# Second phase reworked: one 512-column neighbour matmul per block, degrees counted on the Vector engine, the tile epilogue split over three engines, and the projection steps reordered

A Trainium2 kernel in raw Bass, reviewed for correctness before it was run.

## The reference

~~~python
import numpy as np
import jax
import jax.numpy as jnp
def _softmax(x, axis=-1):
    return jax.nn.softmax(x, axis=axis)
def _gelu(x):
    return jax.nn.gelu(x, approximate=True)
def _silu(x):
    return jax.nn.silu(x)
def _sigmoid(x):
    return jax.nn.sigmoid(x)
def _layernorm(x, axis=-1, eps=1e-05):
    m = jnp.mean(x, axis=axis, keepdims=True)
    v = jnp.var(x, axis=axis, keepdims=True)
    return (x - m) / jnp.sqrt(v + eps)
def _scatter_add(tgt, idx, src, axis=0):
    return tgt.at[idx].add(src)
def _segment_sum(src, seg, n):
    return jax.ops.segment_sum(src, seg, n)
kernel_name = 'mk_adj_preln_d1_adj_r2_3eb7bd'
def setup_inputs(seed: int=0):
    np.random.seed(seed)
    _w = jnp.asarray
    def _rec_inputs():
        import jax
        import jax.numpy as jnp
        _gk = jax.random.key(seed)
        x = -0.0002928 + 1 * jax.random.normal(jax.random.fold_in(_gk, 1), (4096, 256), jnp.float32)
        _w = (1.0 + jnp.arange(4096, dtype=jnp.float32)) ** (-0.5)
        _w = _w / _w.mean()
        _pij = jnp.clip(0.000976562 * _w[:, None] * _w[None, :], 0.0, 1.0)
        _a = jax.random.uniform(jax.random.fold_in(_gk, 2), (4096, 4096)) < _pij
        adj = _a.astype(jnp.int32)
        return (x, adj)
    x, adj = _rec_inputs()
    def _L0_gnn_setup():
        import jax, jax.numpy as jnp
        import numpy as np
        N, D_IN, D_OUT = (4096, 256, 256)
        key = jax.random.key(seed)
        ks = jax.random.split(key, 8)
        scale_in = 1.0 / np.sqrt(D_IN)
        scale_cat = 1.0 / np.sqrt(2 * D_OUT)
        return {'x': jax.random.normal(ks[0], (N, D_IN), dtype=jnp.float32), 'adj': jax.random.randint(ks[1], (N, N), 0, 2, dtype=jnp.int32), 'W_self': jax.random.uniform(ks[2], (D_IN, D_OUT), jnp.float32, -scale_in, scale_in), 'b_self': jax.random.uniform(ks[3], (D_OUT,), jnp.float32, -scale_in, scale_in), 'W_nb': jax.random.uniform(ks[4], (D_IN, D_OUT), jnp.float32, -scale_in, scale_in), 'b_nb': jax.random.uniform(ks[5], (D_OUT,), jnp.float32, -scale_in, scale_in), 'W_comb': jax.random.uniform(ks[6], (2 * D_OUT, D_OUT), jnp.float32, -scale_cat, scale_cat), 'b_comb': jax.random.uniform(ks[7], (D_OUT,), jnp.float32, -scale_cat, scale_cat)}
    _L0_gnn_all = _L0_gnn_setup()
    _L0_gnn_in = {k: v for k, v in _L0_gnn_all.items() if k in ('W_self', 'b_self', 'W_nb', 'b_nb', 'W_comb', 'b_comb')}
    del _L0_gnn_all
    return {'x': x, 'adj': adj, 'L0_gnn_W_self': _L0_gnn_in['W_self'], 'L0_gnn_b_self': _L0_gnn_in['b_self'], 'L0_gnn_W_nb': _L0_gnn_in['W_nb'], 'L0_gnn_b_nb': _L0_gnn_in['b_nb'], 'L0_gnn_W_comb': _L0_gnn_in['W_comb'], 'L0_gnn_b_comb': _L0_gnn_in['b_comb']}
def reference(x, adj, L0_gnn_W_self, L0_gnn_b_self, L0_gnn_W_nb, L0_gnn_b_nb, L0_gnn_W_comb, L0_gnn_b_comb):
    import jax
    import jax.numpy as jnp
    def _L0_gnn_ref(x, adj, W_self, b_self, W_nb, b_nb, W_comb, b_comb):
        import jax, jax.numpy as jnp
        import numpy as np
        N, D_IN, D_OUT = (4096, 256, 256)
        mask = (adj > 0).astype(x.dtype)
        deg = jnp.sum(mask, axis=1, keepdims=True)
        agg = mask @ x / jnp.maximum(deg, 1.0)
        self_f = x @ W_self + b_self
        nb_f = agg @ W_nb + b_nb
        combined = jnp.concatenate([self_f, nb_f], axis=-1)
        out = combined @ W_comb + b_comb
        return jax.nn.relu(out)
    h = jnp.maximum(_layernorm(x, axis=-1), 0.0)
    x = x + _L0_gnn_ref(h, adj, L0_gnn_W_self, L0_gnn_b_self, L0_gnn_W_nb, L0_gnn_b_nb, L0_gnn_W_comb, L0_gnn_b_comb)
    return x
_drawn_inputs = setup_inputs
def setup_inputs(seed=0):
    import zlib
    import numpy as np
    out = dict(_drawn_inputs(seed))
    spreads = {}
    factors = {'L0_gnn_b_self': 5.977, 'L0_gnn_b_nb': 5.284, 'L0_gnn_b_comb': 3.14}
    for name, (base, spread) in spreads.items():
        noise = np.random.default_rng([zlib.crc32(name.encode()), seed]).standard_normal(out[name].shape)
        drawn = base * np.exp(spread * noise) if base else spread * noise
        out[name] = jnp.asarray(drawn.astype(out[name].dtype))
    for name, factor in factors.items():
        out[name] = (out[name] * factor).astype(out[name].dtype)
    return out
~~~

## The kernel before

This version passed the check below.

~~~python
from contextlib import ExitStack
import concourse.bass as bass
from concourse import mybir
ALU = mybir.AluOpType
ACT = mybir.ActivationFunctionType
F32 = mybir.dt.float32
F16 = mybir.dt.float16
I32 = mybir.dt.int32
P = 128
EPS = 1e-5
LIMIT = 1024.0
MAGNITUDE = 0x7FFFFFFF
EXPONENT = 0x7F800000
INVERSE = 254 << 23
TINY = 1e-30
GROUP = 4
BODY = 8
MASKS = 4
RAWS = 2 * MASKS
Z_BANKS = 4
WARM_UP = 10
def gnn_kernel(nc, x, adj_t, w_self_t, w_nb_t, w_comb, b_hidden, b_comb, out):
    N, D = x.shape
    T = N // P
    KC = D // P
    HALF = T * P // 2
    DW = D + 1
    PITCH = D + 8
    x_dram = x.rearrange("(p t) d -> p t d", p=P)
    out_dram = out.rearrange("(p t) d -> p t d", p=P)
    with ExitStack() as ctx:
        def sb(name, shape, dt):
            return ctx.enter_context(nc.sbuf_tensor(name, shape, dt))
        def psum(name, shape, dt):
            return ctx.enter_context(nc.psum_tensor(name, shape, dt))
        def sem(name):
            return ctx.enter_context(nc.semaphore(name))
        x_sb = sb("x_sb", [P, T, D], F32)
        s_sb = sb("s_sb", [P, T, D], F32)
        z_hi = sb("z_hi", [P, T, PITCH], F16)
        z_lo = sb("z_lo", [P, T, D], F16)
        raw = sb("raw", [P, RAWS, HALF], I32)
        mask = sb("mask", [P, MASKS, 2 * HALF], F16)
        mask_halves = mask[:, :, :].rearrange("p s (e n) -> p (s e) n", e=2)
        w_fold = sb("w_fold", [P, KC, 2 * D], F32)
        unscale = sb("unscale", [P, D], F32)
        bias = sb("bias", [P, D], F32)
        ident = sb("ident", [P, P], F32)
        ones = sb("ones", [P, P], F32)
        h = sb("h", [P, 2, D], F32)
        h_t = sb("h_t", [P, 2, KC, P], F32)
        moments = sb("moments", [P, GROUP, 6], F32)
        mean_sum = sb("mean_sum", [P, GROUP], F32)
        mean_gap = sb("mean_gap", [P, GROUP], F32)
        square_sum = sb("square_sum", [P, GROUP], F32)
        within = sb("within", [P, GROUP], F32)
        between = sb("between", [P, GROUP], F32)
        var_eps = sb("var_eps", [P, GROUP], F32)
        std = sb("std", [P, GROUP], F32)
        r0 = sb("r0", [P, GROUP], F32)
        newton_a = sb("newton_a", [P, GROUP], F32)
        newton_b = sb("newton_b", [P, GROUP], F32)
        rstd = sb("rstd", [P, 2, GROUP], F32)
        shift = sb("shift", [P, 2, GROUP], F32)
        deg = sb("deg", [P, 1], F32)
        rdeg = sb("rdeg", [P, 1], F32)
        mean_nb = sb("mean_nb", [P, D], F32)
        pre = sb("pre", [P, D], F32)
        b_cols = sb("b_cols", [P, 2 * KC], F32)
        w_stage = mask[:, MASKS - 1, :].bitcast(F32)
        ws_t = w_stage[:, 0:KC * D].rearrange("p (c n) -> p c n", c=KC)
        wn_t = w_stage[:, KC * D:2 * KC * D].rearrange("p (c n) -> p c n", c=KC)
        wc = w_stage[:, 2 * KC * D:4 * KC * D].rearrange("p (c n) -> p c n", c=2 * KC)
        stage2 = mask[:, MASKS - 2, :].bitcast(F32)
        abs_wn = stage2[:, 0:KC * D].rearrange("p (c n) -> p c n", c=KC)
        b_wide = stage2[:, KC * D:KC * D + 2 * KC * P].rearrange("p (c n) -> p c n", c=2 * KC)
        b_comb_bc = stage2[:, 5 * D:6 * D]
        share = stage2[:, 6 * D:7 * D]
        rescale = stage2[:, 7 * D:8 * D]
        acc = [psum(f"acc{i}", [P, 512], F32) for i in range(2)]
        ps_ht = [psum(f"ps_ht{i}", [P, 512], F32) for i in range(2)]
        ps_zs = [psum(f"ps_zs{i}", [P, 512], F32) for i in range(Z_BANKS)]
        ps_wn, ps_ws = ps_zs[0:KC], ps_zs[KC:2 * KC]
        ps_colsum, ps_bias = acc
        x_landed = [sem(f"x_landed{i}") for i in range(2)]
        wn_landed = sem("wn_landed")
        ws_landed = sem("ws_landed")
        biases_landed = sem("biases_landed")
        early_landed = [sem(f"early_landed{i}") for i in range(2)]
        raw_landed = [sem(f"raw_landed{i}") for i in range(RAWS)]
        ident_zero = sem("ident_zero")
        ident_ready = sem("ident_ready")
        degree_ones_ready = sem("degree_ones_ready")
        ones_ready = sem("ones_ready")
        b_wide_ready = sem("b_wide_ready")
        wn_folded = sem("wn_folded")
        ws_folded = sem("ws_folded")
        ws_ready = sem("ws_ready")
        abs_ready = sem("abs_ready")
        colsum_ready = sem("colsum_ready")
        share_ready = sem("share_ready")
        unscale_ready = sem("unscale_ready")
        rescale_ready = sem("rescale_ready")
        bias_summed = sem("bias_summed")
        bias_ready = sem("bias_ready")
        wn_ready = sem("wn_ready")
        moments_ready = sem("moments_ready")
        sums_ready = sem("sums_ready")
        parts_ready = sem("parts_ready")
        var_ready = sem("var_ready")
        std_ready = sem("std_ready")
        r0_ready = sem("r0_ready")
        newton_a_ready = sem("newton_a_ready")
        newton_b_ready = sem("newton_b_ready")
        rstd_ready = sem("rstd_ready")
        shift_ready = sem("shift_ready")
        h_ready = sem("h_ready")
        ht_in_psum = sem("ht_in_psum")
        ht_ready = sem("ht_ready")
        zs_in_psum = sem("zs_in_psum")
        zs_copied = sem("zs_copied")
        zs_taken = sem("zs_taken")
        bias_added = sem("bias_added")
        converted = sem("converted")
        tile_summed = sem("tile_summed")
        deg_ready = sem("deg_ready")
        rdeg_ready = sem("rdeg_ready")
        acc_taken = sem("acc_taken")
        pre_ready = sem("pre_ready")
        out_ready = sem("out_ready")
        stored = sem("stored")
        def row(tensor, t):
            if isinstance(t, int):
                return tensor[:, t, :]
            return tensor[:, bass.ds(t, 1), :].rearrange("p a n -> p (a n)")
        block = ctx.enter_context(nc.Block())
        @block.sync
        def _(sp):
            def load_x(group):
                tiles = slice(group * GROUP, (group + 1) * GROUP)
                sp.dma_start(x_sb[:, tiles, :], x_dram[:, tiles, :]).then_inc(x_landed[group % 2], 16)
            wc_dram = w_comb.rearrange("(c p) n -> p c n", p=P)
            sp.dma_start(wn_t, w_nb_t.rearrange("(c p) n -> p c n", p=P)).then_inc(wn_landed, 16)
            sp.dma_start(wc[:, KC:2 * KC, :], wc_dram[:, KC:2 * KC, :]).then_inc(wn_landed, 16)
            load_x(0)
            sp.dma_start(b_cols[:, :], b_hidden).then_inc(biases_landed, 16)
            sp.dma_start(b_comb_bc, b_comb.broadcast_to([P, D])).then_inc(biases_landed, 16)
            sp.dma_start(ws_t, w_self_t.rearrange("(c p) n -> p c n", p=P)).then_inc(ws_landed, 16)
            sp.dma_start(wc[:, 0:KC, :], wc_dram[:, 0:KC, :]).then_inc(ws_landed, 16)
            load_x(1)
            for group in range(2, T // GROUP):
                sp.wait_ge(x_landed[group % 2], 16 * (group // 2))
                load_x(group)
            for half in range(RAWS):
                if half >= 2:
                    sp.wait_ge(early_landed[half % 2], 16 * (half // 2))
                sp.dma_start(raw[:, half, :], adj_t[half]).then_inc(early_landed[half % 2], 16)
            with sp.Fori(1, T // MASKS) as turn:
                for slot in range(RAWS):
                    sp.wait_ge(converted, turn * RAWS + (slot + 1 - RAWS))
                    sp.dma_start(raw[:, slot, :],
                                 adj_t[bass.ds(turn * RAWS + slot, 1)].rearrange("a p n -> p (a n)")
                                 ).then_inc(raw_landed[slot], 16)
        @block.gpsimd
        def _(pool):
            nc.gpsimd.memset(ident[:], 0.0).then_inc(ident_zero, 1)
            pool.wait_ge(ident_zero, 1)
            nc.gpsimd.affine_select(out=ident[:], in_=ident[:], compare_op=ALU.not_equal, fill=1.0, base=0,
                                    pattern=[[-1, P]], channel_multiplier=1).then_inc(ident_ready, 1)
            nc.gpsimd.memset(z_hi[:, :, D:DW], 1.0).then_inc(degree_ones_ready, 1)
            pool.wait_ge(ones_ready, 1)
            pool.wait_ge(biases_landed, 2 * 16)
            for c in range(2 * KC):
                last = nc.gpsimd.tensor_scalar(b_wide[:, c, :], ones[:], b_cols[:, c:c + 1], None, ALU.mult)
            last.then_inc(b_wide_ready, 1)
            pool.wait_ge(bias_ready, 1)
            def add_bias(t):
                pool.wait_ge(zs_copied, t + 1)
                nc.gpsimd.tensor_tensor(row(s_sb, t), row(s_sb, t), bias[:], ALU.add).then_inc(bias_added, 1)
            with pool.Fori(0, T) as t:
                add_bias(t)
        @block.scalar
        def _(act):
            def normalise(t, k):
                pair, q = k // GROUP, k % GROUP
                nc.scalar.activation(h[:, k % 2, :], row(x_sb, t), ACT.Relu, bias=shift[:, pair, q:q + 1],
                                     scale=rstd[:, pair, q:q + 1]).then_inc(h_ready, 1)
            def take_ht(t, b):
                act.wait_ge(ht_in_psum, t + 1)
                nc.scalar.copy(h_t[:, b].rearrange("p c n -> p (c n)"), ps_ht[b][:, 0:D]).then_inc(ht_ready, 1)
            def copy_zs(t, b):
                act.wait_ge(zs_in_psum, t + 1)
                nc.scalar.copy(row(z_hi, t)[:, 0:D], ps_zs[b][:, 0:D])
                nc.scalar.copy(row(s_sb, t), ps_zs[b][:, D:2 * D]).then_inc(zs_copied, 1)
            def project(turn):
                peeled = isinstance(turn, int)
                for k in range(BODY):
                    t = turn * BODY + k
                    if k % GROUP == 0:
                        group = turn * (BODY // GROUP) + k // GROUP
                        act.wait_ge(var_ready, group + 1)
                        nc.scalar.activation(std[:], var_eps[:], ACT.Sqrt).then_inc(std_ready, 1)
                        act.wait_ge(shift_ready, group + 1)
                    if not peeled or k >= 2:
                        act.wait_ge(ht_in_psum, t - 1)
                    normalise(t, k)
                    if not peeled or k >= 3:
                        act.wait_ge(zs_in_psum, t - 2)
                    if not peeled or k >= 1:
                        take_ht(t - 1, (k - 1) % 2)
                    if peeled and k == 0:
                        act.wait_ge(ws_folded, 1)
                        for c in range(KC):
                            last = nc.scalar.copy(w_fold[:, c, D:2 * D], ps_ws[c][:, 0:D])
                        last.then_inc(ws_ready, 1)
                    if not peeled or k >= 2:
                        copy_zs(t - 2, (k - 2) % Z_BANKS)
            project(0)
            with act.Fori(1, T // BODY) as turn:
                project(turn)
            act.wait_ge(zs_in_psum, T - 2)
            take_ht(T - 1, 1)
            copy_zs(T - 2, (T - 2) % Z_BANKS)
            copy_zs(T - 1, (T - 1) % Z_BANKS)
            with act.Fori(0, T // MASKS - 1) as turn:
                act.wait_ge(out_ready, (turn + 1) * MASKS)
                act.dma_start(out_dram[:, bass.ds(turn * MASKS, MASKS), :],
                              x_sb[:, bass.ds(turn * MASKS, MASKS), :]).then_inc(stored, 16)
            for t in range(T - MASKS, T):
                act.wait_ge(out_ready, t + 1)
                act.dma_start(out_dram[:, t, :], x_sb[:, t, :]).then_inc(stored, 16)
            act.wait_ge(stored, 16 * (T // MASKS - 1 + MASKS))
        @block.vector
        def _(dve):
            def variance(group):
                for q in range(GROUP):
                    last = nc.vector.bn_stats(moments[:, q, :], row(x_sb, group * GROUP + q))
                last.then_inc(moments_ready, 1)
                dve.wait_ge(moments_ready, group + 1)
                nc.vector.tensor_tensor(mean_sum[:], moments[:, :, 1], moments[:, :, 4], ALU.add)
                nc.vector.tensor_tensor(mean_gap[:], moments[:, :, 1], moments[:, :, 4], ALU.subtract)
                nc.vector.tensor_tensor(square_sum[:], moments[:, :, 2], moments[:, :, 5],
                                        ALU.add).then_inc(sums_ready, 1)
                dve.wait_ge(sums_ready, group + 1)
                nc.vector.tensor_scalar(within[:], square_sum[:], 1.0 / D, EPS, ALU.mult, ALU.add)
                nc.vector.scalar_tensor_tensor(out=between[:], in0=mean_gap[:], scalar=0.25, in1=mean_gap[:],
                                               op0=ALU.mult, op1=ALU.mult).then_inc(parts_ready, 1)
                dve.wait_ge(parts_ready, group + 1)
                nc.vector.tensor_tensor(var_eps[:], within[:], between[:], ALU.add).then_inc(var_ready, 1)
            def normaliser(group, pair, peeled):
                dve.wait_ge(std_ready, group + 1)
                nc.vector.reciprocal(r0[:], std[:]).then_inc(r0_ready, 1)
                dve.wait_ge(r0_ready, group + 1)
                nc.vector.tensor_tensor(newton_a[:], var_eps[:], r0[:], ALU.mult).then_inc(newton_a_ready, 1)
                dve.wait_ge(newton_a_ready, group + 1)
                nc.vector.scalar_tensor_tensor(out=newton_b[:], in0=newton_a[:], scalar=-0.5, in1=r0[:],
                                               op0=ALU.mult, op1=ALU.mult).then_inc(newton_b_ready, 1)
                dve.wait_ge(newton_b_ready, group + 1)
                if not peeled:
                    dve.wait_ge(h_ready, (group - 1) * GROUP)
                nc.vector.scalar_tensor_tensor(out=rstd[:, pair, :], in0=newton_b[:], scalar=1.5, in1=r0[:],
                                               op0=ALU.add, op1=ALU.mult).then_inc(rstd_ready, 1)
                dve.wait_ge(rstd_ready, group + 1)
                nc.vector.scalar_tensor_tensor(out=shift[:, pair, :], in0=mean_sum[:], scalar=-0.5,
                                               in1=rstd[:, pair, :], op0=ALU.mult,
                                               op1=ALU.mult).then_inc(shift_ready, 1)
            def low_part(group):
                for q in range(GROUP):
                    t, b = group * GROUP + q, q % Z_BANKS
                    dve.wait_ge(zs_copied, t + 1)
                    nc.vector.tensor_tensor(row(z_lo, t), ps_zs[b][:, 0:D], row(z_hi, t)[:, 0:D],
                                            ALU.subtract).then_inc(zs_taken, 1)
            def to_mask(half):
                nc.vector.tensor_scalar(row(mask_halves, half), row(raw, half), 0, None,
                                        ALU.is_gt).then_inc(converted, 1)
            nc.vector.memset(ones[:], 1.0).then_inc(ones_ready, 1)
            dve.wait_ge(x_landed[0], 16)
            variance(0)
            dve.wait_ge(wn_folded, 1)
            for c in range(KC):
                last = nc.vector.tensor_scalar(abs_wn[:, c, :].bitcast(I32), ps_wn[c][:, 0:D].bitcast(I32),
                                               MAGNITUDE, None, ALU.bitwise_and)
            last.then_inc(abs_ready, 1)
            normaliser(0, 0, True)
            dve.wait_ge(colsum_ready, 1)
            nc.vector.tensor_scalar(share, ps_colsum[:, 0:D], TINY, 1.0 / LIMIT,
                                    ALU.max, ALU.mult).then_inc(share_ready, 1)
            dve.wait_ge(share_ready, 1)
            nc.vector.tensor_scalar(unscale[:].bitcast(I32), share.bitcast(I32), EXPONENT, None,
                                    ALU.bitwise_and).then_inc(unscale_ready, 1)
            dve.wait_ge(unscale_ready, 1)
            nc.vector.tensor_scalar(rescale.bitcast(I32), unscale[:].bitcast(I32), -1.0, float(INVERSE),
                                    ALU.mult, ALU.add).then_inc(rescale_ready, 1)
            dve.wait_ge(rescale_ready, 1)
            for c in range(KC):
                last = nc.vector.tensor_tensor(w_fold[:, c, 0:D], ps_wn[c][:, 0:D], rescale, ALU.mult)
            last.then_inc(wn_ready, 1)
            dve.wait_ge(bias_summed, 1)
            nc.vector.tensor_tensor(bias[:], ps_bias[:, 0:D], b_comb_bc, ALU.add).then_inc(bias_ready, 1)
            dve.wait_ge(x_landed[1], 16)
            variance(1)
            normaliser(1, 1, True)
            low_part(0)
            dve.wait_ge(early_landed[0], 16)
            to_mask(0)
            with dve.Fori(1, T // BODY) as turn:
                dve.wait_ge(x_landed[0], turn * 16 + 16)
                variance(turn * 2)
                normaliser(turn * 2, 0, False)
                dve.wait_ge(early_landed[1], turn * 16)
                to_mask(turn * 2 - 1)
                low_part(turn * 2 - 1)
                dve.wait_ge(x_landed[1], turn * 16 + 16)
                variance(turn * 2 + 1)
                normaliser(turn * 2 + 1, 1, False)
                dve.wait_ge(early_landed[0], turn * 16 + 16)
                to_mask(turn * 2)
                low_part(turn * 2)
            low_part(T // GROUP - 1)
            dve.wait_ge(early_landed[1], 16 * RAWS // 2)
            to_mask(RAWS - 1)
            dve.wait_ge(bias_added, T)
            def finish(t, b):
                dve.wait_ge(tile_summed, t + 1)
                nc.vector.tensor_scalar(deg[:], acc[b][:, D:DW], 1.0, None, ALU.max).then_inc(deg_ready, 1)
                dve.wait_ge(deg_ready, t + 1)
                nc.vector.reciprocal(rdeg[:], deg[:]).then_inc(rdeg_ready, 1)
                dve.wait_ge(rdeg_ready, t + 1)
                nc.vector.scalar_tensor_tensor(out=mean_nb[:], in0=acc[b][:, 0:D], scalar=rdeg[:], in1=unscale[:],
                                               op0=ALU.mult, op1=ALU.mult).then_inc(acc_taken, 1)
                dve.wait_ge(acc_taken, t + 1)
                nc.vector.tensor_tensor(pre[:], mean_nb[:], row(s_sb, t), ALU.add).then_inc(pre_ready, 1)
                dve.wait_ge(pre_ready, t + 1)
                nc.vector.scalar_tensor_tensor(out=row(x_sb, t), in0=pre[:], scalar=0.0, in1=row(x_sb, t),
                                               op0=ALU.max, op1=ALU.add).then_inc(out_ready, 1)
            with dve.Fori(0, T // MASKS - 1) as turn:
                for k in range(MASKS):
                    finish(turn * MASKS + k, k % 2)
                    for slot in (2 * k, 2 * k + 1):
                        dve.wait_ge(raw_landed[slot], turn * 16 + 16)
                        to_mask(slot)
            for k in range(MASKS):
                finish(T - MASKS + k, k % 2)
        @block.tensor
        def _(pe):
            pe.wait_ge(ones_ready, 1)
            for _ in range(WARM_UP):
                nc.tensor.matmul(ps_bias[:, 0:P], ones[:], ones[:], start=True, stop=True)
            def fold(w_t, offset, target, c):
                for m in range(KC):
                    last = nc.tensor.matmul(target[c][:, 0:D], w_t[:, m, c * P:(c + 1) * P], wc[:, offset + m, :],
                                            start=(m == 0), stop=(m == KC - 1))
                return last
            pe.wait_ge(wn_landed, 2 * 16)
            for c in range(KC):
                last = fold(wn_t, KC, ps_wn, c)
            last.then_inc(wn_folded, 1)
            pe.wait_ge(ws_landed, 2 * 16)
            fold(ws_t, 0, ps_ws, 0)
            pe.wait_ge(abs_ready, 1)
            for c in range(KC):
                last = nc.tensor.matmul(ps_colsum[:, 0:D], ones[:], abs_wn[:, c, :],
                                        start=(c == 0), stop=(c == KC - 1))
            last.then_inc(colsum_ready, 1)
            fold(ws_t, 0, ps_ws, 1).then_inc(ws_folded, 1)
            pe.wait_ge(b_wide_ready, 1)
            for c in range(2 * KC):
                last = nc.tensor.matmul(ps_bias[:, 0:D], b_wide[:, c, :], wc[:, c, :],
                                        start=(c == 0), stop=(c == 2 * KC - 1))
            last.then_inc(bias_summed, 1)
            pe.wait_ge(ident_ready, 1)
            def transpose_h(t, b):
                pe.wait_ge(h_ready, t + 1)
                for c in range(KC):
                    last = nc.tensor.transpose(ps_ht[b][:, c * P:(c + 1) * P], h[:, b, c * P:(c + 1) * P], ident[:])
                last.then_inc(ht_in_psum, 1)
            def products(t, b, bank):
                pe.wait_ge(ht_ready, t + 1)
                for c in range(KC):
                    last = nc.tensor.matmul(ps_zs[bank][:, :], h_t[:, b, c, :], w_fold[:, c, :],
                                            start=(c == 0), stop=(c == KC - 1))
                last.then_inc(zs_in_psum, 1)
            def project(turn):
                peeled = isinstance(turn, int)
                for k in range(BODY):
                    t = turn * BODY + k
                    if not peeled or k >= 2:
                        pe.wait_ge(ht_ready, t - 1)
                    transpose_h(t, k % 2)
                    if peeled and k == 1:
                        pe.wait_ge(wn_ready, 1)
                        pe.wait_ge(ws_ready, 1)
                    if not peeled or k > Z_BANKS:
                        pe.wait_ge(zs_taken, t - Z_BANKS)
                    if not peeled or k >= 1:
                        products(t - 1, (k - 1) % 2, (k - 1) % Z_BANKS)
            project(0)
            with pe.Fori(1, T // BODY) as turn:
                project(turn)
            pe.wait_ge(zs_taken, T - Z_BANKS)
            products(T - 1, 1, (T - 1) % Z_BANKS)
            pe.wait_ge(degree_ones_ready, 1)
            def sum_tile(t, k):
                peeled = isinstance(t, int)
                b = k % 2
                if not peeled or k >= 2:
                    pe.wait_ge(acc_taken, t - 1)
                for j in range(T):
                    if j % (T // 2) == 0:
                        pe.wait_ge(converted, t * 2 + (1 + j // (T // 2)))
                    if peeled and k == 0 and j >= T - GROUP:
                        pe.wait_ge(zs_taken, j + 1)
                    m = mask[:, k, j * P:(j + 1) * P]
                    if j < T - 1:
                        nc.tensor.matmul(acc[b][:, 0:DW], m, z_hi[:, j, 0:DW], start=(j == 0), stop=False)
                        nc.tensor.matmul(acc[b][:, 0:D], m, z_lo[:, j, :], start=False, stop=False)
                    else:
                        nc.tensor.matmul(acc[b][:, 0:D], m, z_lo[:, j, :], start=False, stop=False)
                        nc.tensor.matmul(acc[b][:, 0:DW], m, z_hi[:, j, 0:DW], start=False,
                                         stop=True).then_inc(tile_summed, 1)
            for k in range(MASKS):
                sum_tile(k, k)
            with pe.Fori(1, T // MASKS) as turn:
                for k in range(MASKS):
                    sum_tile(turn * MASKS + k, k)
def kernel(x, adj, L0_gnn_W_self, L0_gnn_b_self, L0_gnn_W_nb, L0_gnn_b_nb, L0_gnn_W_comb, L0_gnn_b_comb):
    import numpy as np
    import concourse.bacc as bacc
    from concourse.bass_utils import run_bass_kernel_spmd
    x, adj = np.asarray(x), np.asarray(adj)
    N, D = x.shape
    T, KC = N // P, D // P
    adj_t = adj.reshape(P, T, P, 2, T // 2).transpose(1, 3, 2, 4, 0).reshape(2 * T, P, N // 2)
    columns = [np.asarray(b).reshape(KC, P).T for b in (L0_gnn_b_self, L0_gnn_b_nb)]
    arrays = {
        "x": x,
        "adj_t": adj_t,
        "w_self_t": np.asarray(L0_gnn_W_self).T,
        "w_nb_t": np.asarray(L0_gnn_W_nb).T,
        "w_comb": np.asarray(L0_gnn_W_comb),
        "b_hidden": np.concatenate(columns, axis=1),
        "b_comb": np.asarray(L0_gnn_b_comb).reshape(1, D),
    }
    arrays = {name: np.ascontiguousarray(a) for name, a in arrays.items()}
    nc = bacc.Bacc("TRN2", target_bir_lowering=False, num_devices=1)
    ins = [nc.dram_tensor(name, a.shape, mybir.dt.from_np(a.dtype), kind="ExternalInput").ap()
           for name, a in arrays.items()]
    out = nc.dram_tensor("out", (N, D), F32, kind="ExternalOutput").ap()
    gnn_kernel(nc, *ins, out)
    return run_bass_kernel_spmd(nc, [arrays], core_ids=[0]).results[0]["out"]
~~~

## The change

The high and low fp16 halves of z now lie side by side, so each mask block needs one 512-column matmul instead of two narrower ones. The degree comes from a tree of fp16 adds over the mask, followed by a one-column matmul against ones. The finishing work of each tile is shared between Vector, Scalar and GpSimd. In the projection, the square root for each group is issued earlier and the low parts are taken at shifted positions, so that engines wait less for one another.

~~~diff
--- before.py
+++ after.py
@@ -14,8 +14,9 @@
 INVERSE = 254 << 23
 TINY = 1e-30
 GROUP = 4
 BODY = 8
+LEVELS = 5
 MASKS = 4
 RAWS = 2 * MASKS
 Z_BANKS = 4
 WARM_UP = 10
@@ -23,10 +24,8 @@
     N, D = x.shape
     T = N // P
     KC = D // P
     HALF = T * P // 2
-    DW = D + 1
-    PITCH = D + 8
     x_dram = x.rearrange("(p t) d -> p t d", p=P)
     out_dram = out.rearrange("(p t) d -> p t d", p=P)
     with ExitStack() as ctx:
         def sb(name, shape, dt):
@@ -36,20 +35,23 @@
         def sem(name):
             return ctx.enter_context(nc.semaphore(name))
         x_sb = sb("x_sb", [P, T, D], F32)
         s_sb = sb("s_sb", [P, T, D], F32)
-        z_hi = sb("z_hi", [P, T, PITCH], F16)
-        z_lo = sb("z_lo", [P, T, D], F16)
+        z = sb("z", [P, T, 2 * D], F16)
         raw = sb("raw", [P, RAWS, HALF], I32)
         mask = sb("mask", [P, MASKS, 2 * HALF], F16)
         mask_halves = mask[:, :, :].rearrange("p s (e n) -> p (s e) n", e=2)
         w_fold = sb("w_fold", [P, KC, 2 * D], F32)
         unscale = sb("unscale", [P, D], F32)
         bias = sb("bias", [P, D], F32)
         ident = sb("ident", [P, P], F32)
         ones = sb("ones", [P, P], F32)
-        h = sb("h", [P, 2, D], F32)
-        h_t = sb("h_t", [P, 2, KC, P], F32)
+        ones_column = sb("ones_column", [P, 1], F16)
+        h_space = sb("h_space", [P, 4, D], F32)
+        h = h_space[:, 0:2, :]
+        h_t = h_space[:, 2:4, :].rearrange("p b (c n) -> p b c n", c=KC)
+        block_sums = h_space[:, :, :].rearrange("p b n -> p (b n)").bitcast(F16)
+        counts = sb("counts", [P, 2, P], F16)
         moments = sb("moments", [P, GROUP, 6], F32)
         mean_sum = sb("mean_sum", [P, GROUP], F32)
         mean_gap = sb("mean_gap", [P, GROUP], F32)
         square_sum = sb("square_sum", [P, GROUP], F32)
@@ -63,9 +65,10 @@
         rstd = sb("rstd", [P, 2, GROUP], F32)
         shift = sb("shift", [P, 2, GROUP], F32)
         deg = sb("deg", [P, 1], F32)
         rdeg = sb("rdeg", [P, 1], F32)
-        mean_nb = sb("mean_nb", [P, D], F32)
+        low_sum = sb("low_sum", [P, D], F32)
+        whole_sum = sb("whole_sum", [P, D], F32)
         pre = sb("pre", [P, D], F32)
         b_cols = sb("b_cols", [P, 2 * KC], F32)
         w_stage = mask[:, MASKS - 1, :].bitcast(F32)
         ws_t = w_stage[:, 0:KC * D].rearrange("p (c n) -> p c n", c=KC)
@@ -81,17 +84,17 @@
         ps_ht = [psum(f"ps_ht{i}", [P, 512], F32) for i in range(2)]
         ps_zs = [psum(f"ps_zs{i}", [P, 512], F32) for i in range(Z_BANKS)]
         ps_wn, ps_ws = ps_zs[0:KC], ps_zs[KC:2 * KC]
         ps_colsum, ps_bias = acc
+        ps_deg = ps_ht
         x_landed = [sem(f"x_landed{i}") for i in range(2)]
         wn_landed = sem("wn_landed")
         ws_landed = sem("ws_landed")
         biases_landed = sem("biases_landed")
         early_landed = [sem(f"early_landed{i}") for i in range(2)]
         raw_landed = [sem(f"raw_landed{i}") for i in range(RAWS)]
         ident_zero = sem("ident_zero")
         ident_ready = sem("ident_ready")
-        degree_ones_ready = sem("degree_ones_ready")
         ones_ready = sem("ones_ready")
         b_wide_ready = sem("b_wide_ready")
         wn_folded = sem("wn_folded")
         ws_folded = sem("ws_folded")
@@ -122,12 +125,16 @@
         zs_taken = sem("zs_taken")
         bias_added = sem("bias_added")
         converted = sem("converted")
         tile_summed = sem("tile_summed")
+        counts_step = [sem(f"counts_step{i}") for i in range(LEVELS)]
         deg_ready = sem("deg_ready")
         rdeg_ready = sem("rdeg_ready")
-        acc_taken = sem("acc_taken")
+        low_sum_ready = sem("low_sum_ready")
+        whole_sum_ready = sem("whole_sum_ready")
+        scaled_ready = sem("scaled_ready")
         pre_ready = sem("pre_ready")
+        relu_ready = sem("relu_ready")
         out_ready = sem("out_ready")
         stored = sem("stored")
         def row(tensor, t):
             if isinstance(t, int):
@@ -166,9 +173,8 @@
             nc.gpsimd.memset(ident[:], 0.0).then_inc(ident_zero, 1)
             pool.wait_ge(ident_zero, 1)
             nc.gpsimd.affine_select(out=ident[:], in_=ident[:], compare_op=ALU.not_equal, fill=1.0, base=0,
                                     pattern=[[-1, P]], channel_multiplier=1).then_inc(ident_ready, 1)
-            nc.gpsimd.memset(z_hi[:, :, D:DW], 1.0).then_inc(degree_ones_ready, 1)
             pool.wait_ge(ones_ready, 1)
             pool.wait_ge(biases_landed, 2 * 16)
             for c in range(2 * KC):
                 last = nc.gpsimd.tensor_scalar(b_wide[:, c, :], ones[:], b_cols[:, c:c + 1], None, ALU.mult)
@@ -178,8 +184,13 @@
                 pool.wait_ge(zs_copied, t + 1)
                 nc.gpsimd.tensor_tensor(row(s_sb, t), row(s_sb, t), bias[:], ALU.add).then_inc(bias_added, 1)
             with pool.Fori(0, T) as t:
                 add_bias(t)
+            with pool.Fori(0, T) as t:
+                pool.wait_ge(scaled_ready, t + 1)
+                nc.gpsimd.tensor_tensor(pre[:], pre[:], row(s_sb, t), ALU.add).then_inc(pre_ready, 1)
+                pool.wait_ge(relu_ready, t + 1)
+                nc.gpsimd.tensor_tensor(row(x_sb, t), row(x_sb, t), pre[:], ALU.add).then_inc(out_ready, 1)
         @block.scalar
         def _(act):
             def normalise(t, k):
                 pair, q = k // GROUP, k % GROUP
@@ -189,45 +200,63 @@
                 act.wait_ge(ht_in_psum, t + 1)
                 nc.scalar.copy(h_t[:, b].rearrange("p c n -> p (c n)"), ps_ht[b][:, 0:D]).then_inc(ht_ready, 1)
             def copy_zs(t, b):
                 act.wait_ge(zs_in_psum, t + 1)
-                nc.scalar.copy(row(z_hi, t)[:, 0:D], ps_zs[b][:, 0:D])
+                nc.scalar.copy(row(z, t)[:, 0:D], ps_zs[b][:, 0:D])
                 nc.scalar.copy(row(s_sb, t), ps_zs[b][:, D:2 * D]).then_inc(zs_copied, 1)
-            def project(turn):
-                peeled = isinstance(turn, int)
-                for k in range(BODY):
-                    t = turn * BODY + k
-                    if k % GROUP == 0:
-                        group = turn * (BODY // GROUP) + k // GROUP
-                        act.wait_ge(var_ready, group + 1)
-                        nc.scalar.activation(std[:], var_eps[:], ACT.Sqrt).then_inc(std_ready, 1)
-                        act.wait_ge(shift_ready, group + 1)
-                    if not peeled or k >= 2:
-                        act.wait_ge(ht_in_psum, t - 1)
-                    normalise(t, k)
-                    if not peeled or k >= 3:
-                        act.wait_ge(zs_in_psum, t - 2)
-                    if not peeled or k >= 1:
-                        take_ht(t - 1, (k - 1) % 2)
-                    if peeled and k == 0:
-                        act.wait_ge(ws_folded, 1)
-                        for c in range(KC):
-                            last = nc.scalar.copy(w_fold[:, c, D:2 * D], ps_ws[c][:, 0:D])
-                        last.then_inc(ws_ready, 1)
-                    if not peeled or k >= 2:
-                        copy_zs(t - 2, (k - 2) % Z_BANKS)
-            project(0)
+            def deviation(group):
+                act.wait_ge(var_ready, group + 1)
+                nc.scalar.activation(std[:], var_eps[:], ACT.Sqrt).then_inc(std_ready, 1)
+            def step(t, k):
+                first = T if not isinstance(t, int) else t
+                if k % GROUP == 0:
+                    act.wait_ge(shift_ready, t + GROUP)
+                if first >= 2:
+                    act.wait_ge(ht_in_psum, t - 1)
+                normalise(t, k)
+                if first >= 3:
+                    act.wait_ge(zs_in_psum, t - 2)
+                if first >= 1:
+                    take_ht(t - 1, (k - 1) % 2)
+                if first >= 2:
+                    copy_zs(t - 2, (k - 2) % Z_BANKS)
+            deviation(0)
+            step(0, 0)
+            act.wait_ge(ws_folded, 1)
+            for c in range(KC):
+                last = nc.scalar.copy(w_fold[:, c, D:2 * D], ps_ws[c][:, 0:D])
+            last.then_inc(ws_ready, 1)
+            step(1, 1)
+            step(2, 2)
+            deviation(1)
+            for t in range(3, BODY - 1):
+                step(t, t)
             with act.Fori(1, T // BODY) as turn:
-                project(turn)
+                deviation(turn * 2)
+                step(turn * BODY - 1, BODY - 1)
+                for k in range(0, 3):
+                    step(turn * BODY + k, k)
+                deviation(turn * 2 + 1)
+                for k in range(3, BODY - 1):
+                    step(turn * BODY + k, k)
+            step(T - 1, BODY - 1)
             act.wait_ge(zs_in_psum, T - 2)
             take_ht(T - 1, 1)
             copy_zs(T - 2, (T - 2) % Z_BANKS)
             copy_zs(T - 1, (T - 1) % Z_BANKS)
+            def finish(t, b):
+                act.wait_ge(tile_summed, t + 1)
+                nc.scalar.copy(low_sum[:], acc[b][:, D:2 * D]).then_inc(low_sum_ready, 1)
+                act.wait_ge(pre_ready, t + 1)
+                nc.scalar.activation(pre[:], pre[:], ACT.Relu).then_inc(relu_ready, 1)
             with act.Fori(0, T // MASKS - 1) as turn:
+                for k in range(MASKS):
+                    finish(turn * MASKS + k, k % 2)
                 act.wait_ge(out_ready, (turn + 1) * MASKS)
                 act.dma_start(out_dram[:, bass.ds(turn * MASKS, MASKS), :],
                               x_sb[:, bass.ds(turn * MASKS, MASKS), :]).then_inc(stored, 16)
             for t in range(T - MASKS, T):
+                finish(t, t % 2)
                 act.wait_ge(out_ready, t + 1)
                 act.dma_start(out_dram[:, t, :], x_sb[:, t, :]).then_inc(stored, 16)
             act.wait_ge(stored, 16 * (T // MASKS - 1 + MASKS))
         @block.vector
@@ -262,18 +291,17 @@
                                                op0=ALU.add, op1=ALU.mult).then_inc(rstd_ready, 1)
                 dve.wait_ge(rstd_ready, group + 1)
                 nc.vector.scalar_tensor_tensor(out=shift[:, pair, :], in0=mean_sum[:], scalar=-0.5,
                                                in1=rstd[:, pair, :], op0=ALU.mult,
-                                               op1=ALU.mult).then_inc(shift_ready, 1)
-            def low_part(group):
-                for q in range(GROUP):
-                    t, b = group * GROUP + q, q % Z_BANKS
-                    dve.wait_ge(zs_copied, t + 1)
-                    nc.vector.tensor_tensor(row(z_lo, t), ps_zs[b][:, 0:D], row(z_hi, t)[:, 0:D],
-                                            ALU.subtract).then_inc(zs_taken, 1)
+                                               op1=ALU.mult).then_inc(shift_ready, GROUP)
+            def low_part(t, b):
+                dve.wait_ge(zs_copied, t + 1)
+                nc.vector.tensor_tensor(row(z, t)[:, D:2 * D], ps_zs[b][:, 0:D], row(z, t)[:, 0:D],
+                                        ALU.subtract).then_inc(zs_taken, 1)
             def to_mask(half):
                 nc.vector.tensor_scalar(row(mask_halves, half), row(raw, half), 0, None,
                                         ALU.is_gt).then_inc(converted, 1)
+            nc.vector.memset(ones_column[:], 1.0)
             nc.vector.memset(ones[:], 1.0).then_inc(ones_ready, 1)
             dve.wait_ge(x_landed[0], 16)
             variance(0)
             dve.wait_ge(wn_folded, 1)
@@ -299,48 +327,74 @@
             nc.vector.tensor_tensor(bias[:], ps_bias[:, 0:D], b_comb_bc, ALU.add).then_inc(bias_ready, 1)
             dve.wait_ge(x_landed[1], 16)
             variance(1)
             normaliser(1, 1, True)
-            low_part(0)
+            for t in range(0, GROUP - 1):
+                low_part(t, t % Z_BANKS)
             dve.wait_ge(early_landed[0], 16)
             to_mask(0)
             with dve.Fori(1, T // BODY) as turn:
                 dve.wait_ge(x_landed[0], turn * 16 + 16)
                 variance(turn * 2)
                 normaliser(turn * 2, 0, False)
                 dve.wait_ge(early_landed[1], turn * 16)
                 to_mask(turn * 2 - 1)
-                low_part(turn * 2 - 1)
+                for t in range(-GROUP - 1, -1):
+                    low_part(turn * BODY + t, t % Z_BANKS)
                 dve.wait_ge(x_landed[1], turn * 16 + 16)
                 variance(turn * 2 + 1)
                 normaliser(turn * 2 + 1, 1, False)
                 dve.wait_ge(early_landed[0], turn * 16 + 16)
                 to_mask(turn * 2)
-                low_part(turn * 2)
-            low_part(T // GROUP - 1)
+                for t in range(-1, GROUP - 1):
+                    low_part(turn * BODY + t, t % Z_BANKS)
+            for t in range(T - GROUP - 1, T):
+                low_part(t, t % Z_BANKS)
             dve.wait_ge(early_landed[1], 16 * RAWS // 2)
             to_mask(RAWS - 1)
-            dve.wait_ge(bias_added, T)
+            def count(t, k):
+                for level in range(LEVELS):
+                    width = HALF >> level
+                    if level == 0:
+                        left, right = mask[:, k, 0:HALF], mask[:, k, HALF:2 * HALF]
+                    else:
+                        dve.wait_ge(counts_step[level - 1], t + 1)
+                        left, right = block_sums[:, 0:width], block_sums[:, width:2 * width]
+                    target = block_sums[:, 0:width] if level < LEVELS - 1 else counts[:, k % 2, :]
+                    nc.vector.tensor_tensor(target, left, right, ALU.add).then_inc(counts_step[level], 1)
             def finish(t, b):
                 dve.wait_ge(tile_summed, t + 1)
-                nc.vector.tensor_scalar(deg[:], acc[b][:, D:DW], 1.0, None, ALU.max).then_inc(deg_ready, 1)
+                nc.vector.tensor_scalar(deg[:], ps_deg[b][:, 0:1], 1.0, None, ALU.max).then_inc(deg_ready, 1)
+                dve.wait_ge(low_sum_ready, t + 1)
+                nc.vector.tensor_tensor(whole_sum[:], acc[b][:, 0:D], low_sum[:], ALU.add).then_inc(whole_sum_ready, 1)
                 dve.wait_ge(deg_ready, t + 1)
                 nc.vector.reciprocal(rdeg[:], deg[:]).then_inc(rdeg_ready, 1)
                 dve.wait_ge(rdeg_ready, t + 1)
-                nc.vector.scalar_tensor_tensor(out=mean_nb[:], in0=acc[b][:, 0:D], scalar=rdeg[:], in1=unscale[:],
-                                               op0=ALU.mult, op1=ALU.mult).then_inc(acc_taken, 1)
-                dve.wait_ge(acc_taken, t + 1)
-                nc.vector.tensor_tensor(pre[:], mean_nb[:], row(s_sb, t), ALU.add).then_inc(pre_ready, 1)
-                dve.wait_ge(pre_ready, t + 1)
-                nc.vector.scalar_tensor_tensor(out=row(x_sb, t), in0=pre[:], scalar=0.0, in1=row(x_sb, t),
-                                               op0=ALU.max, op1=ALU.add).then_inc(out_ready, 1)
-            with dve.Fori(0, T // MASKS - 1) as turn:
+                dve.wait_ge(whole_sum_ready, t + 1)
+                if not isinstance(t, int) or t > 0:
+                    dve.wait_ge(out_ready, t)
+                nc.vector.scalar_tensor_tensor(out=pre[:], in0=whole_sum[:], scalar=rdeg[:], in1=unscale[:],
+                                               op0=ALU.mult, op1=ALU.mult).then_inc(scaled_ready, 1)
+            def replace(turn, k):
+                for slot in (2 * k, 2 * k + 1):
+                    dve.wait_ge(raw_landed[slot], turn * 16 + 16)
+                    to_mask(slot)
+            count(0, 0)
+            count(1, 1)
+            finish(0, 0)
+            replace(0, 0)
+            for k in range(1, MASKS):
+                if k + 1 < MASKS:
+                    count(k + 1, k + 1)
+                finish(k, k % 2)
+                replace(0, k)
+            with dve.Fori(1, T // MASKS - 1) as turn:
                 for k in range(MASKS):
+                    count(turn * MASKS + k, k)
                     finish(turn * MASKS + k, k % 2)
-                    for slot in (2 * k, 2 * k + 1):
-                        dve.wait_ge(raw_landed[slot], turn * 16 + 16)
-                        to_mask(slot)
+                    replace(turn, k)
             for k in range(MASKS):
+                count(T - MASKS + k, k)
                 finish(T - MASKS + k, k % 2)
         @block.tensor
         def _(pe):
             pe.wait_ge(ones_ready, 1)
@@ -398,27 +452,23 @@
             with pe.Fori(1, T // BODY) as turn:
                 project(turn)
             pe.wait_ge(zs_taken, T - Z_BANKS)
             products(T - 1, 1, (T - 1) % Z_BANKS)
-            pe.wait_ge(degree_ones_ready, 1)
             def sum_tile(t, k):
                 peeled = isinstance(t, int)
                 b = k % 2
                 if not peeled or k >= 2:
-                    pe.wait_ge(acc_taken, t - 1)
+                    pe.wait_ge(scaled_ready, t - 1)
                 for j in range(T):
                     if j % (T // 2) == 0:
                         pe.wait_ge(converted, t * 2 + (1 + j // (T // 2)))
-                    if peeled and k == 0 and j >= T - GROUP:
+                    if peeled and k == 0 and j >= T - GROUP - 1:
                         pe.wait_ge(zs_taken, j + 1)
-                    m = mask[:, k, j * P:(j + 1) * P]
-                    if j < T - 1:
-                        nc.tensor.matmul(acc[b][:, 0:DW], m, z_hi[:, j, 0:DW], start=(j == 0), stop=False)
-                        nc.tensor.matmul(acc[b][:, 0:D], m, z_lo[:, j, :], start=False, stop=False)
-                    else:
-                        nc.tensor.matmul(acc[b][:, 0:D], m, z_lo[:, j, :], start=False, stop=False)
-                        nc.tensor.matmul(acc[b][:, 0:DW], m, z_hi[:, j, 0:DW], start=False,
-                                         stop=True).then_inc(tile_summed, 1)
+                    last = nc.tensor.matmul(acc[b][:, :], mask[:, k, j * P:(j + 1) * P], z[:, j, :],
+                                            start=(j == 0), stop=(j == T - 1))
+                pe.wait_ge(counts_step[LEVELS - 1], t + 1)
+                nc.tensor.matmul(ps_deg[b][:, 0:1], counts[:, b, :], ones_column[:],
+                                 start=True, stop=True).then_inc(tile_summed, 1)
             for k in range(MASKS):
                 sum_tile(k, k)
             with pe.Fori(1, T // MASKS) as turn:
                 for k in range(MASKS):
~~~

## The check

The check is the build for the chip, then a run in the instruction-level simulator with its race detector on. The run must end, and the outputs must be finite and agree with the reference within bounds. The ways it can end:

A. it passes
B. a data race: two accesses to the same memory (SBUF, PSUM or DRAM) that nothing orders, a PSUM bank conflict among them
C. a semaphore race: a wait that different increments can meet, or an increment or clear that is not ordered with a wait and can change what the wait sees
D. deadlock or hang: instructions wait on each other for ever, whether the build finds the cycle, the simulator stops, or the run times out
E. NaN or inf turns up in an output or on the way
F. wrong values: finite, but they differ from the reference by more than the check allows
G. a read of memory that was never written or still holds another tile's data, or an access out of bounds
H. the build refuses the kernel: no space, an operand or instruction that the hardware rules do not allow, or a check of the builder such as low-precision accumulation
I. the chip stops the program with an error

## The review, before the run

Sizes: T=32, HALF=2048, GROUP=4, BODY=8, MASKS=4, LEVELS=5.

**Projection order.** ACT's `deviation(1)` follows `step(2, 2)`, which needs only `products(0)`. `deviation(2)` follows `step(6, 6)`, which needs `products(4)` and so `zs_taken >= 1`; DVE has already given 3. Turn 1 takes tiles 3..6 and then 7..10, and the tail takes 27..31. `products(10)` needs 7 and has 7; `products(30)` needs 27 and has 27. No cycle.

`shift_ready` rises by 4 per group and is awaited at `t + GROUP`, so the counts agree. The skill overview says compute semaphores increment by 1, so the step of 4 is a small build risk.

**Degree.** Widths 2048, 1024, 512, 256 and 128 end in 32-block sums of at most 32, exact in fp16. `counts` against `ones_column` gives the column sum per destination. `counts[b]` is rewritten only after `finish(t-2)` has seen `tile_summed`.

**Aliases.** `block_sums` covers `h` and `h_t`. DVE reaches `count(0, 0)` after `zs_copied >= 32`, which follows PE's last read of `h_t`. `ps_deg` reuses `ps_ht` after ACT's last `take_ht`, through the same chain and `counts_step[4]`.

**PSUM.** `acc` is 512 fp32, one bank; eight banks in all. ACT reads `acc[b]` first, and DVE waits on `low_sum_ready` before reading the same bank. PE reuses both banks after `scaled_ready >= t-1`.

**Epilogue buffers.** `low_sum` is rewritten after `pre_ready`, which follows DVE's read. `pre` is rewritten after `out_ready >= t`. `whole_sum` and `rdeg` are covered through `low_sum_ready`. `converted` still totals 8 + 56 = 64, and `raw_landed` matches `turn * 16 + 16`. Mask reads in `count` follow their `to_mask` with self-waits between.

**Space.** About 212,064 bytes per partition with 32-byte padding, against about 212,800 usable. Tight, but it fits.

**GpSimd: the place to trust least.** The old version had `dve.wait_ge(bias_added, T)` before any read of the biased `s_sb`. That line is gone. `bias_added` is still incremented 32 times and now has no waiter.

The reader has moved to GpSimd: `nc.gpsimd.tensor_tensor(pre[:], pre[:], row(s_sb, t), ALU.add)`. At t=0 it reads `s_sb[0]`, which `add_bias(0)` wrote on the same engine. Its only wait is `scaled_ready >= 1`. That traces back through DVE, PE and ACT, none of which waits on anything GpSimd posted after `add_bias(0)`. No semaphore path joins writer and reader.

From t=1 the path exists: `relu_ready >= 1` follows `pre_ready`, which follows every earlier GpSimd instruction. The hole is trip 0 alone.

On silicon, each Q7 core reads the partitions it wrote itself, 31 instructions later, so wrong numbers are unlikely. The question is what the race detector demands. Elsewhere the kernel fences every same-engine read after write, GpSimd included: `pool.wait_ge(ident_zero, 1)` stands between the memset and `affine_select`. The skill's GPSIMD page says completion gates only what waits on the instruction's semaphore, not the next Pool instruction.

**A second unfenced pair.** `count(0, 0)` and `count(1, 1)` run back to back. Level 4 of the first reads `block_sums[:, 0:256]`, and level 0 of the second overwrites it with no wait. This is a write after read on one in-order engine, milder than the first. Later counts are separated by the `deg_ready` wait in `finish`.

**Numerics.** High and low sums are kept separately in fp32 and added once, the same precision as before. Every operand is written before it is read.

Adding `pool.wait_ge(bias_added, T)` between the two GpSimd loops, and a wait on `counts_step[LEVELS - 1]` before reusing `block_sums`, would close both.

A 36%, B 52%, C 2%, D 2%, E 1%, F 2%, G 1%, H 3%, I 1%.

Forecast: B

## The result

The version failed with a data race.

~~~text
RaceCondition: Single-core race (core 0)
WRITE(h_space) without proper synchronization with prior op READ(h_space) which is DVE instruction #175, but this WRITE is only synchronized with DVE instructions through #174.
Prior Instruction I-972 : DVE TensorTensor wait:S[counts_step3]>=1 out=[dt.float16@counts_set:[[256, 128], [1, 128]]] in=[dt.float16@h_space_set:[[2048, 128], [1, 128]], dt.float16@h_space_set+128:[[2048, 128], [1, 128]]] op=AluOpType.add  update:S[counts_step4]++1
Current Instruction I-973 : DVE TensorTensor out=[dt.float16@h_space_set:[[2048, 128], [1, 2048]]] in=[dt.float16@mask_set+4096:[[16384, 128], [1, 2048]], dt.float16@mask_set+6144:[[16384, 128], [1, 2048]]] op=AluOpType.add  update:S[counts_step0]++1
~~~

## The repair

A later version passed the same check. Against the failing version:

~~~diff
--- before.py
+++ after.py
@@ -185,6 +185,7 @@
                 nc.gpsimd.tensor_tensor(row(s_sb, t), row(s_sb, t), bias[:], ALU.add).then_inc(bias_added, 1)
             with pool.Fori(0, T) as t:
                 add_bias(t)
+            pool.wait_ge(bias_added, T)
             with pool.Fori(0, T) as t:
                 pool.wait_ge(scaled_ready, t + 1)
                 nc.gpsimd.tensor_tensor(pre[:], pre[:], row(s_sb, t), ALU.add).then_inc(pre_ready, 1)
@@ -378,23 +379,17 @@
                 for slot in (2 * k, 2 * k + 1):
                     dve.wait_ge(raw_landed[slot], turn * 16 + 16)
                     to_mask(slot)
-            count(0, 0)
-            count(1, 1)
-            finish(0, 0)
-            replace(0, 0)
-            for k in range(1, MASKS):
-                if k + 1 < MASKS:
-                    count(k + 1, k + 1)
-                finish(k, k % 2)
-                replace(0, k)
+            def main_turn(turn, last):
+                for k in range(MASKS):
+                    t = turn * MASKS + k
+                    count(t, k)
+                    finish(t, k % 2)
+                    if not last:
+                        replace(turn, k)
+            main_turn(0, False)
             with dve.Fori(1, T // MASKS - 1) as turn:
-                for k in range(MASKS):
-                    count(turn * MASKS + k, k)
-                    finish(turn * MASKS + k, k % 2)
-                    replace(turn, k)
-            for k in range(MASKS):
-                count(T - MASKS + k, k)
-                finish(T - MASKS + k, k % 2)
+                main_turn(turn, False)
+            main_turn(T // MASKS - 1, True)
         @block.tensor
         def _(pe):
             pe.wait_ge(ones_ready, 1)
~~~

## Which parts matter

Each of these was run through the same check:

- only the part of the repair at lines 188 to 188 (from `with pool.Fori(0, T) as t:`) of the failing version: failed with a data race, as before
- only the part of the repair at lines 381 to 397 (from `count(0, 0)`) of the failing version: failed with a data race ("RaceCondition: Single-core race (core 0) / READ(s_sb) without proper synchronization with prior op WRITE(s_sb) which is Pool instruction #12, but this READ is only synchronized with Pool instructions through #11. / Prior Instruction I-193 :  PL TensorTensor out=[dt.float32@s_sb_set:R[Pool_tmp_198][[8192, 128], [1, 256]]] in=[dt.float32@s_sb_set:R[Pool_tmp_198][[8192, 128], [1, 256]], dt.float32@bias_set:[[256, 128], [1, 256]]] op=AluOpType.add  update:S[bias_added]++1")

## Why

**First race, as reported.** `block_sums` is a view of `h_space` that holds the partial sums of one count. Each `count` starts by writing `block_sums[:, 0:2048]` from the mask and then halves the width. Its level 4 reads `block_sums[:, 0:128]` and `block_sums[:, 128:256]` into `counts`. Levels 1 to 4 wait on `counts_step[level - 1]`. Level 0 has no wait at all.

The failing version starts with two counts in a row:

`count(0, 0)`
`count(1, 1)`

The message names exactly this pair. I-972 waits for `counts_step3` to reach 1, writes `counts` at offset 0 and reads `h_space` at 0 and 128. That is level 4 of `count(0, 0)`. I-973 reads the mask at 4096 and 6144. One mask slot is 2 × 2048 = 4096 elements, so this is slot 1 and level 0 of `count(1, 1)`.

I-973 carries no wait. The last wait in DVE's stream is I-972's own, on `counts_step3`, which covers level 3. This fits "through #174", with level 4 as #175. The increment of `counts_step4` is awaited only by PE, in `sum_tile`. A write to 2048 elements therefore follows a read of the first 256 with no semaphore between them.

This is the only such adjacency. Every later level 0 comes after a `finish`. The wait on `deg_ready` there is met by a DVE instruction later than the preceding count. In the turns that do not look ahead, the wait on `tile_summed` also covers the count, through PE's wait on `counts_step[LEVELS - 1]`.

**Second race, behind the first.** The old version had `dve.wait_ge(bias_added, T)` before the reader of the biased `s_sb`. The change removed that line and moved the reader to GpSimd, after the `add_bias` loop. On its first trip the reader waits only for `scaled_ready` to reach 1. That chain passes through no wait on `bias_added`, which nothing awaits any more. With only the count order repaired, the check fails on READ(s_sb) after a Pool WRITE(s_sb) that increments `bias_added`.

The `s_sb` race stayed hidden because that read needs `scaled_ready` from `finish(0, 0)`. DVE issues `finish(0, 0)` after `count(1, 1)`, where the first race had already stopped the run.

**What the repair does.** `main_turn(0, False)` makes the first turn run count, finish, replace for each tile. `count(1, 1)` now follows `finish(0, 0)`, whose `dve.wait_ge(tile_summed, t + 1)` depends on PE having seen `counts_step[LEVELS - 1]` reach 1. The level-4 read is then ordered before the new write.

`pool.wait_ge(bias_added, T)` waits for all 32 increments, so every biased row is complete before any is read.

Both parts supply real semaphore order and do not merely silence the check. The runs show that both are needed. With the Pool wait alone the check fails "with a data race, as before". With the reordering alone it fails on `s_sb`.

The calls of `main_turn` for the middle loop and for the last turn keep the earlier order of work. They only fold the code together.

The repair gives up the one-tile look-ahead of the first turn. Keeping it and adding a DVE wait on `counts_step[LEVELS - 1]` between the two counts should also order them, but this was not run.

**Not settled.** The `s_sb` message, as shown, gives the writer's row as a register and does not print the reading instruction, so it does not say which tile was read. By the code only the first trip of the second Pool loop lacks the order. From the next trip on, the wait on `relu_ready` depends on `pre_ready`, which a later Pool instruction posted.

## On a chip

Harm is unlikely but not ruled out, and nothing was run on a chip. For `s_sb`, the Trainium skill's page "GPSIMD Engine Reference" says each core serves its own 16 partitions of every instruction and reports the stale-read hazard for partitions that a different core wrote, while here writer and reader touch the same partitions. For `h_space`, the stale accesses measured without a semaphore on the skill's page "VectorE: DVE Perf Modes" are reads after writes; for this write after a read on one engine no measurement is shown.

## The review in hindsight

The review chose B and named both races before the run. Two steps decided it: seeing that `bias_added` "now has no waiter", and setting level 4 of `count(0, 0)` against level 0 of `count(1, 1)`. Its two proposed fences match the two places the repair touched. The Pool wait is the same line.

The ranking was the weak point. It called GpSimd "the place to trust least" and the `block_sums` pair "a write after read on one in-order engine, milder than the first". The checker stopped on the `block_sums` pair first.

Code order shows why. `count(1, 1)` precedes `finish(0, 0)`, and `finish(0, 0)` posts the `scaled_ready` that the `s_sb` read needs. The word "milder" does not say in what sense. If it meant that the detector treats a same-engine write after a read more leniently, the message shows otherwise.

## What to carry to other kernels

When work moves to another engine, look up each semaphore that loses its last waiter, and ask what now orders its writer with the reader that moved. Here the simulator's race detector demanded a semaphore path even between two instructions of one engine, for a write after a read on DVE and for a read after a write on GpSimd. When a helper that uses one scratch buffer is called twice in a row for look-ahead, check that its first write waits for the last read of the previous call. After one race is fixed, look for another behind it, since the run stops at the first.
